# A change to a kernel

A Trainium2 kernel in Tile for eight cores. Each change is traced through the code before it is run; then its result is given, and at the end why.

## The inputs

From the reference program:

~~~python
kernel_name = 'mk_flamingo_gated_d1_seqx_r4_378b94'
~~~

The reference program's inputs, by name, type and shape, before any split over the cores:

~~~text
x: bfloat16 [16, 256, 256]
ctx_1024: bfloat16 [16, 256, 256]
g_xattn: bfloat16 [1]
g_ffn: bfloat16 [1]
L0_xattn_gamma_media: bfloat16 [256]
L0_xattn_beta_media: bfloat16 [256]
L0_xattn_gamma_lat: bfloat16 [256]
L0_xattn_beta_lat: bfloat16 [256]
L0_xattn_Wq: bfloat16 [256, 1024]
L0_xattn_bq: bfloat16 [1024]
L0_xattn_Wkv: bfloat16 [256, 2048]
L0_xattn_bkv: bfloat16 [2048]
L0_xattn_Wo: bfloat16 [1024, 256]
L0_xattn_bo: bfloat16 [256]
L0_ffn_Wg: bfloat16 [256, 8]
L0_ffn_bg: bfloat16 [8]
L0_ffn_W1: bfloat16 [8, 256, 1024]
L0_ffn_b1: bfloat16 [8, 1024]
L0_ffn_W2: bfloat16 [8, 1024, 256]
L0_ffn_b2: bfloat16 [8, 256]
~~~

## The kernel

This version passes the check below.

~~~python
import numpy as np
from concourse import bass, mybir
AF = mybir.ActivationFunctionType
OP = mybir.AluOpType
AX = mybir.AxisListType
BF = mybir.dt.bfloat16
F32 = mybir.dt.float32
EPS = 1e-5
H, DH, D, INNER, E, F = 8, 128, 256, 1024, 8, 1024
def input_shard_spec():
    s = (("core_a", "core_b", "hbm"), None, None)
    return {"x": s, "ctx_1024": s}
def kernel(tc, ins, outs):
    nc = tc.nc
    ins = {k: v[(slice(None),) * len(v.shape)] for k, v in ins.items()}
    x, ctx = ins["x"], ins["ctx_1024"]
    Wq, Wkv, Wo = ins["L0_xattn_Wq"], ins["L0_xattn_Wkv"], ins["L0_xattn_Wo"]
    W1, W2 = ins["L0_ffn_W1"], ins["L0_ffn_W2"]
    out = outs[0][:, :, :]
    ident_np = np.eye(128, dtype=np.float32)
    ident_d = nc.inline_tensor(ident_np, name="ident_c")
    iota_d = nc.inline_tensor(np.tile(np.arange(8, dtype=np.float32), (128, 1)), name="iota8_c")
    with (
        tc.sbuf_pool(name="const", bufs=1) as cp,
        tc.sbuf_pool(name="work", bufs=2) as wp,
    ):
        def load_tokens(src, name):
            t = cp.tile([128, 4, D], BF, name=name)
            v = src.flatten_outer_dims().rearrange("(n p) d -> p n d", p=128)
            nc.sync.dma_start(out=t[:], in_=v)
            return t
        xt = load_tokens(x, "xt")
        ct = load_tokens(ctx, "ct")
        ident = cp.tile([128, 128], F32, name="ident")
        nc.scalar.dma_start(out=ident[:], in_=ident_d[:])
        rows = cp.tile([128, 128], BF, name="rows")
        nc.vector.memset(rows[:], 0.0)
        R = {}
        r0 = 0
        for nm, n in (("L0_xattn_gamma_media", 2), ("L0_xattn_beta_media", 2), ("L0_xattn_gamma_lat", 2),
                      ("L0_xattn_beta_lat", 2), ("L0_xattn_bq", 8), ("L0_xattn_bkv", 16), ("L0_ffn_b1", 64)):
            src = ins[nm]
            src = src.flatten() if len(src.shape) > 1 else src
            nc.scalar.dma_start(out=rows[r0:r0 + n, :], in_=src.rearrange("(n p) -> n p", p=128))
            R[nm] = r0
            r0 += n
        wq = cp.tile([128, 2, INNER], BF, name="wq")
        nc.sync.dma_start(out=wq[:], in_=Wq.rearrange("(k p) n -> p k n", p=128))
        wkv = cp.tile([128, 2, 2 * INNER], BF, name="wkv")
        nc.sync.dma_start(out=wkv[:], in_=Wkv.rearrange("(k p) n -> p k n", p=128))
        wo = cp.tile([128, 8, D], BF, name="wo")
        nc.sync.dma_start(out=wo[:], in_=Wo.rearrange("(k p) n -> p k n", p=128))
        bo = cp.tile([1, D], BF, name="bo")
        nc.scalar.dma_start(out=bo[:], in_=ins["L0_xattn_bo"].rearrange("(o n) -> o n", o=1))
        ga = cp.tile([128, 2], BF, name="ga")
        nc.scalar.dma_start(out=ga[:, 0:1], in_=ins["g_xattn"].rearrange("(o n) -> o n", o=1).broadcast_to([128, 1]))
        nc.scalar.dma_start(out=ga[:, 1:2], in_=ins["g_ffn"].rearrange("(o n) -> o n", o=1).broadcast_to([128, 1]))
        bg = cp.tile([128, E], BF, name="bg")
        nc.scalar.dma_start(out=bg[:], in_=ins["L0_ffn_bg"].rearrange("(o n) -> o n", o=1).broadcast_to([128, E]))
        wg = cp.tile([128, 2, E], BF, name="wg")
        nc.scalar.dma_start(out=wg[:], in_=ins["L0_ffn_Wg"].rearrange("(k p) n -> p k n", p=128))
        b2 = cp.tile([E, D], BF, name="b2")
        nc.scalar.dma_start(out=b2[:], in_=ins["L0_ffn_b2"])
        iota8 = cp.tile([128, E], F32, name="iota8")
        nc.scalar.dma_start(out=iota8[:], in_=iota_d[:])
        w1, w2 = [], []
        for e in range(E):
            a = cp.tile([128, 2, F], BF, name=f"w1_{e}")
            nc.sync.dma_start(out=a[:], in_=W1[e].rearrange("(k p) n -> p k n", p=128))
            w1.append(a)
            b = cp.tile([128, 8, D], BF, name=f"w2_{e}")
            nc.sync.dma_start(out=b[:], in_=W2[e].rearrange("(k p) n -> p k n", p=128))
            w2.append(b)
        identb = cp.tile([128, 128], BF, name="identb")
        nc.vector.tensor_copy(identb[:], ident[:])
        ones = cp.tile([1, 128], BF, name="ones")
        nc.vector.memset(ones[:], 1.0)
        tg = cp.tile([128, 2], F32, name="tg")
        nc.scalar.activation(tg[:], ga[:], AF.Tanh)
        wgf = cp.tile([128, 2, E], F32, name="wgf")
        nc.gpsimd.tensor_copy(wgf[:], wg[:])
        bgf = cp.tile([128, E], F32, name="bgf")
        nc.gpsimd.tensor_copy(bgf[:], bg[:])
        cols = cp.tile([128, 128], F32, name="cols")
        x2 = cp.tile([128, 4, D], F32, name="x2")
        scale = DH ** -0.5
        def stats(src, mul, add, tag):
            st = wp.tile([128, 6], F32, name="st", bufs=4)
            nc.vector.bn_stats(st[:], src)
            mv = wp.tile([128, 2], F32, name="mv", bufs=4)
            nc.vector.bn_aggr(mv[:], st[:])
            r = wp.tile([128, 1], F32, name="rs", bufs=4)
            nc.vector.tensor_scalar(r[:], mv[:, 1:2], mul, add, OP.mult, OP.add)
            nc.scalar.activation(r[:], r[:], AF.Ln)
            nc.scalar.activation(r[:], r[:], AF.Exp, scale=-0.5)
            return mv, r
        with tc.sbuf_pool(name="att", bufs=1) as ap_, tc.sbuf_pool(name="awork", bufs=2) as awp:
            kvT = ap_.tile([128, 2, 1024], BF, name="kvT")
            qT = ap_.tile([128, H, 512], BF, name="qT")
            kT = ap_.tile([128, H, 1024], BF, name="kT")
            vv = ap_.tile([128, 8, INNER], BF, name="vv")
            oT = ap_.tile([128, H, 512], BF, name="oT")
            with tc.psum_pool(name="ps_a", bufs=2) as pp:
                pc = pp.tile([128, 128], BF, name="pt", tag="pt")
                nc.tensor.transpose(pc[:], rows[:], identb[:])
                nc.vector.tensor_copy(cols[:], pc[:])
                cs = cp.tile([128, 8], F32, name="cs")
                nc.vector.tensor_scalar(cs[:], cols[:, R["L0_xattn_bq"]:R["L0_xattn_bq"] + 8], scale, None, OP.mult)
                def col(nm, i):
                    return cols[:, R[nm] + i:R[nm] + i + 1]
                for b in range(2):
                    for which, src in (("lat", xt), ("media", ct)):
                        xh = wp.tile([128, 2, D], BF, name="xh", bufs=4)
                        for i in range(2):
                            n = 2 * b + i
                            if which == "lat":
                                mv, r = stats(src[:, n, :], 1.0 + EPS, EPS * EPS, "l")
                            else:
                                mv, r = stats(src[:, n, :], 1.0, EPS, "m")
                            nc.vector.tensor_scalar(xh[:, i, :], src[:, n, :], mv[:, 0:1], r[:], OP.subtract, OP.mult)
                        for k in range(2):
                            pt = pp.tile([128, 256], BF, name="pt", tag="pt")
                            for i in range(2):
                                nc.tensor.transpose(pt[:, i * 128:(i + 1) * 128], xh[:, i, k * 128:(k + 1) * 128], identb[:])
                            o = b * 512 + (256 if which == "lat" else 0)
                            nc.vector.tensor_scalar(kvT[:, k, o:o + 256], pt[:], col(f"L0_xattn_gamma_{which}", k),
                                                    col(f"L0_xattn_beta_{which}", k), OP.mult, OP.add)
            with (
                tc.psum_pool(name="ps_mm", bufs=2) as pmm,
                tc.psum_pool(name="ps_sim", bufs=3) as psim,
                tc.psum_pool(name="ps_pt", bufs=2) as ppt,
                tc.psum_pool(name="ps_o", bufs=1) as po,
            ):
                lat2 = kvT[:].rearrange("p k (b t) -> p k b t", b=2)
                flip = [0]
                def evac(dst, src, bias):
                    flip[0] ^= 1
                    if bias is None:
                        if flip[0]:
                            nc.scalar.copy(dst, src)
                        else:
                            nc.vector.tensor_copy(dst, src)
                    else:
                        if flip[0]:
                            nc.scalar.activation(dst, src, AF.Identity, bias=bias)
                        else:
                            nc.vector.tensor_scalar(dst, src, bias, None, OP.add)
                def proj_v(jt):
                    for c in range(2):
                        p = pmm.tile([128, 512], F32, name="mm", tag="mm")
                        for k in range(2):
                            nc.tensor.matmul(p[:], kvT[:, k, jt * 128:(jt + 1) * 128],
                                             wkv[:, k, INNER + c * 512:INNER + (c + 1) * 512], start=k == 0, stop=k == 1)
                        evac(vv[:, jt, c * 512:(c + 1) * 512], p[:], None)
                def proj_qk(h):
                    p = pmm.tile([128, 512], F32, name="mm", tag="mm")
                    for k in range(2):
                        nc.tensor.matmul(p[:], wq[:, k, h * 128:(h + 1) * 128], lat2[:, k, :, 256:512],
                                         start=k == 0, stop=k == 1)
                    nc.vector.tensor_scalar(qT[:, h, :], p[:], scale, cs[:, h:h + 1], OP.mult, OP.add)
                    for b in range(2):
                        p = pmm.tile([128, 512], F32, name="mm", tag="mm")
                        for k in range(2):
                            nc.tensor.matmul(p[:], wkv[:, k, h * 128:(h + 1) * 128], kvT[:, k, b * 512:(b + 1) * 512],
                                             start=k == 0, stop=k == 1)
                        evac(kT[:, h, b * 512:(b + 1) * 512], p[:], col("L0_xattn_bkv", h))
                def attend(b, h):
                    pt = ppt.tile([128, 4, 256], BF, name="ptT", tag="ptT")
                    for it in range(2):
                        s = psim.tile([128, 512], F32, name="sim", tag="sim")
                        q0 = b * 256 + it * 128
                        nc.tensor.matmul(s[:], qT[:, h, q0:q0 + 128], kT[:, h, b * 512:(b + 1) * 512], start=True, stop=True)
                        nm = wp.tile([128, 1], F32, name="nm", bufs=4)
                        nc.vector.tensor_reduce(nm[:], s[:], AX.X, OP.max, negate=True)
                        P = awp.tile([128, 512], BF, name="P", bufs=4)
                        sm = wp.tile([128, 1], F32, name="sm", bufs=4)
                        nc.scalar.activation(P[:], s[:], AF.Exp, bias=nm[:], accum_out=sm[:])
                        Pn = awp.tile([128, 512], BF, name="Pn", bufs=4)
                        rc = wp.tile([128, 1], F32, name="rc", bufs=4)
                        nc.vector.reciprocal(rc[:], sm[:])
                        nc.gpsimd.tensor_scalar(Pn[:], P[:], rc[:], None, OP.mult)
                        for j in range(4):
                            nc.tensor.transpose(pt[:, j, it * 128:(it + 1) * 128], Pn[:, j * 128:(j + 1) * 128], identb[:])
                    PT = awp.tile([128, 4, 256], BF, name="PT", bufs=3)
                    nc.vector.tensor_copy(PT[:], pt[:])
                    o = po.tile([128, 256], F32, name="o", tag="o")
                    for j in range(4):
                        nc.tensor.matmul(o[:], vv[:, b * 4 + j, h * 128:(h + 1) * 128], PT[:, j, :], start=j == 0, stop=j == 3)
                    nc.vector.tensor_scalar(oT[:, h, b * 256:(b + 1) * 256], o[:], col("L0_xattn_bkv", 8 + h), None, OP.add)
                def project_out(n):
                    p = pmm.tile([128, 512], F32, name="mm", tag="mm")
                    nc.tensor.matmul(p[:, 0:256], ones[:], bo[:], start=True, stop=False)
                    for h in range(H):
                        nc.tensor.matmul(p[:, 0:256], oT[:, h, n * 128:(n + 1) * 128], wo[:, h, :], start=False, stop=h == 7)
                    nc.vector.scalar_tensor_tensor(x2[:, n, :], p[:, 0:256], tg[:, 0:1], xt[:, n, :], OP.mult, OP.add)
                for jt in range(4):
                    proj_v(jt)
                for h in range(H):
                    proj_qk(h)
                    attend(0, h)
                    if h % 2 == 1:
                        proj_v(4 + h // 2)
                project_out(0)
                project_out(1)
                for h in range(H):
                    attend(1, h)
                project_out(2)
                project_out(3)
        with tc.sbuf_pool(name="ffn", bufs=1) as fp:
            xn = fp.tile([128, 4, D], F32, name="xn")
            xnT = fp.tile([128, 2, 512], F32, name="xnT")
            xnTb = fp.tile([128, 2, 512], BF, name="xnTb")
            wts = fp.tile([128, 4, E], F32, name="wts")
            acc = fp.tile([128, 4, D], F32, name="acc")
            with tc.psum_pool(name="ps_g", bufs=2) as pg:
                for n in range(4):
                    mv, r = stats(x2[:, n, :], 1.0, EPS, "f")
                    nc.vector.tensor_scalar(xn[:, n, :], x2[:, n, :], mv[:, 0:1], r[:], OP.subtract, OP.mult)
                    for k in range(2):
                        t = pg.tile([128, 128], F32, name="tt", tag="tt")
                        nc.tensor.transpose(t[:], xn[:, n, k * 128:(k + 1) * 128], ident[:])
                        nc.vector.tensor_copy(xnT[:, k, n * 128:(n + 1) * 128], t[:])
                        nc.scalar.copy(xnTb[:, k, n * 128:(n + 1) * 128], t[:])
                    g = pg.tile([128, E], F32, name="g", tag="g")
                    for k in range(2):
                        nc.tensor.matmul(g[:], xnT[:, k, n * 128:(n + 1) * 128], wgf[:, k, :], start=k == 0, stop=k == 1)
                    gs = wp.tile([128, E], F32, name="gs")
                    nc.vector.tensor_tensor(gs[:], g[:], bgf[:], OP.add)
                    nc.vector.tensor_scalar(gs[:], gs[:], 1.0 / (1.0 + 1e-6), None, OP.mult)
                    mx = wp.tile([128, 8], F32, name="mx")
                    ix = wp.tile([128, 8], mybir.dt.uint32, name="ix")
                    nc.vector.max(mx[:], gs[:])
                    nc.vector.max_index(ix[:], mx[:], gs[:])
                    ixf = wp.tile([128, 2], F32, name="ixf")
                    nc.vector.tensor_copy(ixf[:], ix[:, 0:2])
                    ev = wp.tile([128, 1], F32, name="ev")
                    nc.vector.tensor_tensor(ev[:], mx[:, 1:2], mx[:, 0:1], OP.subtract)
                    nc.scalar.activation(ev[:], ev[:], AF.Exp)
                    a = wp.tile([128, 2], F32, name="aw")
                    nc.vector.tensor_scalar(a[:, 1:2], ev[:], 1.0, None, OP.add)
                    nc.vector.reciprocal(a[:, 0:1], a[:, 1:2])
                    nc.vector.tensor_tensor(a[:, 1:2], a[:, 0:1], ev[:], OP.mult)
                    o1 = wp.tile([128, E], F32, name="o1")
                    nc.vector.tensor_scalar(o1[:], iota8[:], ixf[:, 0:1], a[:, 0:1], OP.is_equal, OP.mult)
                    o2 = wp.tile([128, E], F32, name="o2")
                    nc.vector.tensor_scalar(o2[:], iota8[:], ixf[:, 1:2], a[:, 1:2], OP.is_equal, OP.mult)
                    nc.vector.tensor_tensor(wts[:, n, :], o1[:], o2[:], OP.add)
                    wb = wp.tile([128, E], BF, name="wb")
                    nc.vector.tensor_copy(wb[:], wts[:, n, :])
                    wT = pg.tile([E, 128], BF, name="wT", tag="wT")
                    nc.tensor.transpose(wT[:], wb[:], identb[:])
                    wTs = wp.tile([E, 128], BF, name="wTs")
                    nc.vector.tensor_copy(wTs[:], wT[:])
                    pb = pg.tile([128, D], F32, name="pb", tag="pb")
                    nc.tensor.matmul(pb[:], wTs[:], b2[:], start=True, stop=True)
                    nc.vector.tensor_copy(acc[:, n, :], pb[:])
            with (
                tc.psum_pool(name="ps_h", bufs=4) as ph,
                tc.psum_pool(name="ps_y", bufs=4) as py,
            ):
                for e in range(E):
                    hT = wp.tile([128, 8, 512], BF, name="hT", bufs=2)
                    for m in range(8):
                        p = ph.tile([128, 512], F32, name="hp", tag="hp")
                        for k in range(2):
                            nc.tensor.matmul(p[:], w1[e][:, k, m * 128:(m + 1) * 128], xnTb[:, k, :], start=k == 0, stop=k == 1)
                        nc.scalar.activation(hT[:, m, :], p[:], AF.Silu, bias=col("L0_ffn_b1", e * 8 + m))
                    for n in range(4):
                        y = py.tile([128, D], F32, name="y", tag="y")
                        for m in range(8):
                            nc.tensor.matmul(y[:], hT[:, m, n * 128:(n + 1) * 128], w2[e][:, m, :], start=m == 0, stop=m == 7)
                        nc.vector.scalar_tensor_tensor(acc[:, n, :], y[:], wts[:, n, e:e + 1], acc[:, n, :], OP.mult, OP.add)
            mine = fp.tile([128, 4, D], BF, name="mine")
            every = fp.tile([128, 8, 4, D], BF, name="every")
            for n in range(4):
                nc.vector.scalar_tensor_tensor(mine[:, n, :], acc[:, n, :], tg[:, 1:2], x2[:, n, :], OP.mult, OP.add)
            with tc.collective(replica_groups=[list(range(8))], shared_outs=[every[:]], sems=1) as cc:
                (recv,) = cc.sems
                cc.remote_dma_broadcast_einops(every[:], mine[:], remote_sem=recv, repeat="R p n f -> S p R n f")
                cc.wait_inc(recv, 16, acquire=[every[:]])
            ov = out.flatten_outer_dims().rearrange("(r n p) d -> p (r n) d", p=128, n=4)
            nc.sync.dma_start(out=ov, in_=every[:].rearrange("p r n d -> p (r n) d"))
~~~

## The check

Each version is built for the chip and then run in the instruction-level simulator with its race detector on. The run must end, and the outputs must be finite and agree with the reference within bounds. A version can fail by a data race, a semaphore race, a deadlock, NaN or inf, wrong values, a read of memory that it has not written, or a refusal by the build. The simulator fills memory that was never written with NaN and refuses most reads of bytes that still belong to an earlier tile. Tile gives a tile its slot at its first write; tiles of one tag take their slots in the order in which the code first writes them, while other ready work may be reordered; a deadlock over slots is found when the kernel is built.

## Change 1, to the kernel above

~~~diff
--- before.py
+++ after.py
@@ -19,6 +19,13 @@
     out = outs[0][:, :, :]
     ident_np = np.eye(128, dtype=np.float32)
     ident_d = nc.inline_tensor(ident_np, name="ident_c")
+    F16 = mybir.dt.float16
+    iota1_d = nc.inline_tensor(np.tile(np.arange(1, 513, dtype=np.float16), (128, 1)), name="iota1_c")
+    tri_d = nc.inline_tensor(np.triu(np.ones((128, 128), np.float32), 1), name="tri_c")
+    tt = np.arange(128)
+    wrapA_d = nc.inline_tensor((tt[:, None] % 16 == tt[None, :] % 16).astype(np.float32), name="wrapA_c")
+    wrapB_d = nc.inline_tensor((tt[:, None] // 16 == np.arange(8)[None, :]).astype(np.float32), name="wrapB_c")
+    e512_d = nc.inline_tensor(np.tile(1024.0 * np.arange(8, dtype=np.float32), (128, 1)), name="e512_c")
     iota_d = nc.inline_tensor(np.tile(np.arange(8, dtype=np.float32), (128, 1)), name="iota8_c")
     with (
         tc.sbuf_pool(name="const", bufs=1) as cp,
@@ -63,6 +70,16 @@
         nc.scalar.dma_start(out=b2[:], in_=ins["L0_ffn_b2"])
         iota8 = cp.tile([128, E], F32, name="iota8")
         nc.scalar.dma_start(out=iota8[:], in_=iota_d[:])
+        iota1 = cp.tile([128, 512], F16, name="iota1")
+        nc.scalar.dma_start(out=iota1[:], in_=iota1_d[:])
+        tri = cp.tile([128, 128], F32, name="tri")
+        nc.scalar.dma_start(out=tri[:], in_=tri_d[:])
+        wrapA = cp.tile([128, 128], F32, name="wrapA")
+        nc.scalar.dma_start(out=wrapA[:], in_=wrapA_d[:])
+        wrapB = cp.tile([128, 8], F32, name="wrapB")
+        nc.scalar.dma_start(out=wrapB[:], in_=wrapB_d[:])
+        e512 = cp.tile([128, 8], F32, name="e512")
+        nc.scalar.dma_start(out=e512[:], in_=e512_d[:])
         w1, w2 = [], []
         for e in range(E):
             a = cp.tile([128, 2, F], BF, name=f"w1_{e}")
@@ -76,7 +93,11 @@
         ones = cp.tile([1, 128], BF, name="ones")
         nc.vector.memset(ones[:], 1.0)
         tg = cp.tile([128, 2], F32, name="tg")
-        nc.scalar.activation(tg[:], ga[:], AF.Tanh)
+        nc.scalar.preload_act_table_set("natural_log_exp_and_others")
+        nc.scalar.activation(tg[:], ga[:], AF.Exp, scale=2.0)
+        nc.vector.tensor_scalar(tg[:], tg[:], 1.0, None, OP.add)
+        nc.vector.reciprocal(tg[:], tg[:])
+        nc.vector.tensor_scalar(tg[:], tg[:], -2.0, 1.0, OP.mult, OP.add)
         wgf = cp.tile([128, 2, E], F32, name="wgf")
         nc.gpsimd.tensor_copy(wgf[:], wg[:])
         bgf = cp.tile([128, E], F32, name="bgf")
@@ -178,7 +199,7 @@
                         Pn = awp.tile([128, 512], BF, name="Pn", bufs=4)
                         rc = wp.tile([128, 1], F32, name="rc", bufs=4)
                         nc.vector.reciprocal(rc[:], sm[:])
-                        nc.gpsimd.tensor_scalar(Pn[:], P[:], rc[:], None, OP.mult)
+                        nc.vector.tensor_scalar(Pn[:], P[:], rc[:], None, OP.mult)
                         for j in range(4):
                             nc.tensor.transpose(pt[:, j, it * 128:(it + 1) * 128], Pn[:, j * 128:(j + 1) * 128], identb[:])
                     PT = awp.tile([128, 4, 256], BF, name="PT", bufs=3)
@@ -208,72 +229,156 @@
                 project_out(3)
         with tc.sbuf_pool(name="ffn", bufs=1) as fp:
             xn = fp.tile([128, 4, D], F32, name="xn")
+            xnb = fp.tile([128, 4, D], BF, name="xnb")
             xnT = fp.tile([128, 2, 512], F32, name="xnT")
-            xnTb = fp.tile([128, 2, 512], BF, name="xnTb")
-            wts = fp.tile([128, 4, E], F32, name="wts")
-            acc = fp.tile([128, 4, D], F32, name="acc")
-            with tc.psum_pool(name="ps_g", bufs=2) as pg:
+            xb = fp.tile([128, 4, D], F32, name="xb")
+            w12 = fp.tile([128, 4, 2], F32, name="w12")
+            pos1 = fp.tile([128, 4, E], F32, name="pos1")
+            cnt = fp.tile([128, E], mybir.dt.int32, name="cnt")
+            idx = fp.tile([128, 64], mybir.dt.uint16, name="idx")
+            trib = fp.tile([128, 128], BF, name="trib")
+            nc.gpsimd.tensor_copy(trib[:], tri[:])
+            onesb = fp.tile([128, 128], BF, name="onesb")
+            nc.gpsimd.memset(onesb[:], 1.0)
+            OH = fp.tile([128, 4, 2, E], F32, name="OH")
+            M = fp.tile([128, 4, E], BF, name="M")
+            with tc.psum_pool(name="ps_g", bufs=1) as pg:
+                g = pg.tile([128, 4, E], F32, name="g")
                 for n in range(4):
                     mv, r = stats(x2[:, n, :], 1.0, EPS, "f")
                     nc.vector.tensor_scalar(xn[:, n, :], x2[:, n, :], mv[:, 0:1], r[:], OP.subtract, OP.mult)
+                    nc.gpsimd.tensor_copy(xnb[:, n, :], xn[:, n, :])
+                    t = pg.tile([128, 2, 128], F32, name="tt", tag="tt", bufs=2)
                     for k in range(2):
-                        t = pg.tile([128, 128], F32, name="tt", tag="tt")
-                        nc.tensor.transpose(t[:], xn[:, n, k * 128:(k + 1) * 128], ident[:])
-                        nc.vector.tensor_copy(xnT[:, k, n * 128:(n + 1) * 128], t[:])
-                        nc.scalar.copy(xnTb[:, k, n * 128:(n + 1) * 128], t[:])
-                    g = pg.tile([128, E], F32, name="g", tag="g")
+                        nc.tensor.transpose(t[:, k, :], xn[:, n, k * 128:(k + 1) * 128], ident[:])
+                    nc.scalar.copy(xnT[:, :, n * 128:(n + 1) * 128], t[:])
                     for k in range(2):
-                        nc.tensor.matmul(g[:], xnT[:, k, n * 128:(n + 1) * 128], wgf[:, k, :], start=k == 0, stop=k == 1)
-                    gs = wp.tile([128, E], F32, name="gs")
-                    nc.vector.tensor_tensor(gs[:], g[:], bgf[:], OP.add)
-                    nc.vector.tensor_scalar(gs[:], gs[:], 1.0 / (1.0 + 1e-6), None, OP.mult)
-                    mx = wp.tile([128, 8], F32, name="mx")
-                    ix = wp.tile([128, 8], mybir.dt.uint32, name="ix")
-                    nc.vector.max(mx[:], gs[:])
-                    nc.vector.max_index(ix[:], mx[:], gs[:])
-                    ixf = wp.tile([128, 2], F32, name="ixf")
-                    nc.vector.tensor_copy(ixf[:], ix[:, 0:2])
-                    ev = wp.tile([128, 1], F32, name="ev")
-                    nc.vector.tensor_tensor(ev[:], mx[:, 1:2], mx[:, 0:1], OP.subtract)
-                    nc.scalar.activation(ev[:], ev[:], AF.Exp)
-                    a = wp.tile([128, 2], F32, name="aw")
-                    nc.vector.tensor_scalar(a[:, 1:2], ev[:], 1.0, None, OP.add)
-                    nc.vector.reciprocal(a[:, 0:1], a[:, 1:2])
-                    nc.vector.tensor_tensor(a[:, 1:2], a[:, 0:1], ev[:], OP.mult)
-                    o1 = wp.tile([128, E], F32, name="o1")
-                    nc.vector.tensor_scalar(o1[:], iota8[:], ixf[:, 0:1], a[:, 0:1], OP.is_equal, OP.mult)
-                    o2 = wp.tile([128, E], F32, name="o2")
-                    nc.vector.tensor_scalar(o2[:], iota8[:], ixf[:, 1:2], a[:, 1:2], OP.is_equal, OP.mult)
-                    nc.vector.tensor_tensor(wts[:, n, :], o1[:], o2[:], OP.add)
-                    wb = wp.tile([128, E], BF, name="wb")
-                    nc.vector.tensor_copy(wb[:], wts[:, n, :])
+                        nc.tensor.matmul(g[:, n, :], xnT[:, k, n * 128:(n + 1) * 128], wgf[:, k, :], start=k == 0, stop=k == 1)
+                gs = fp.tile([128, 4, E], F32, name="gs")
+                nc.vector.tensor_tensor(gs[:], g[:], bgf[:, None, :].broadcast_to([128, 4, E]), OP.add)
+                nc.vector.tensor_scalar(gs[:], gs[:], 1.0 / (1.0 + 1e-6), None, OP.mult)
+                mx = fp.tile([128, 4, 8], F32, name="mx")
+                ix = fp.tile([128, 4, 8], mybir.dt.uint32, name="ix")
+                for n in range(4):
+                    nc.vector.max(mx[:, n, :], gs[:, n, :])
+                for n in range(4):
+                    nc.vector.max_index(ix[:, n, :], mx[:, n, :], gs[:, n, :])
+                ixf = fp.tile([128, 4, 2], F32, name="ixf")
+                nc.vector.tensor_copy(ixf[:], ix[:, :, 0:2])
+                nc.vector.tensor_tensor(OH[:], iota8[:, None, None, :].broadcast_to([128, 4, 2, E]),
+                                        ixf[:, :, :, None].broadcast_to([128, 4, 2, E]), OP.is_equal)
+                nc.vector.tensor_tensor(M[:], OH[:, :, 0, :], OH[:, :, 1, :], OP.add)
+                C = pg.tile([128, 4, E], F32, name="C")
+                N = pg.tile([128, E], F32, name="N")
+                for n in range(4):
+                    nc.tensor.matmul(N[:], onesb[:], M[:, n, :], start=n == 0, stop=n == 3)
+                for n in range(4):
+                    for n2 in range(n):
+                        nc.tensor.matmul(C[:, n, :], onesb[:], M[:, n2, :], start=n2 == 0, stop=False)
+                    nc.tensor.matmul(C[:, n, :], trib[:], M[:, n, :], start=n == 0, stop=True)
+                nc.vector.tensor_scalar(cnt[:], N[:], 1.0, None, OP.max)
+                nc.vector.scalar_tensor_tensor(pos1[:], C[:], 1.0, M[:], OP.add, OP.mult)
+                ev = fp.tile([128, 4, 1], F32, name="ev")
+                nc.vector.tensor_tensor(ev[:], mx[:, :, 1:2], mx[:, :, 0:1], OP.subtract)
+                nc.scalar.activation(ev[:], ev[:], AF.Exp)
+                dn = fp.tile([128, 4, 1], F32, name="dn")
+                nc.vector.tensor_scalar(dn[:], ev[:], 1.0, None, OP.add)
+                nc.vector.reciprocal(w12[:, :, 0:1], dn[:])
+                nc.vector.tensor_tensor(w12[:, :, 1:2], w12[:, :, 0:1], ev[:], OP.mult)
+                nc.vector.tensor_scalar(w12[:], w12[:], tg[:, 1:2], None, OP.mult)
+                sl = fp.tile([128, 4, E], F32, name="sl")
+                nc.vector.scalar_tensor_tensor(sl[:], C[:], 2.0, e512[:, None, :].broadcast_to([128, 4, E]), OP.mult, OP.add)
+                so = fp.tile([128, 4, 2, E], F32, name="so")
+                nc.vector.tensor_tensor(so[:], OH[:], sl[:, :, None, :].broadcast_to([128, 4, 2, E]), OP.mult)
+                s12 = fp.tile([128, 4, 2], F32, name="s12")
+                nc.vector.tensor_reduce(s12[:], so[:], AX.X, OP.add)
+                rb = fp.tile([128, 4, 2, 8], F32, name="rb")
+                nc.vector.tensor_tensor(rb[:], wrapB[:, None, None, :].broadcast_to([128, 4, 2, 8]),
+                                        s12[:, :, :, None].broadcast_to([128, 4, 2, 8]), OP.mult)
+                pi = pg.tile([128, 64], F32, name="pi")
+                nc.tensor.matmul(pi[:], wrapA[:], rb[:].rearrange("p a b c -> p (a b c)"), start=True, stop=True)
+                nc.vector.tensor_copy(idx[:], pi[:])
+                wo2 = fp.tile([128, 4, 2, E], F32, name="wo2")
+                nc.vector.tensor_tensor(wo2[:], OH[:], w12[:, :, :, None].broadcast_to([128, 4, 2, E]), OP.mult)
+                wb = fp.tile([128, 4, E], BF, name="wb")
+                nc.vector.tensor_tensor(wb[:], wo2[:, :, 0, :], wo2[:, :, 1, :], OP.add)
+                for n in range(4):
                     wT = pg.tile([E, 128], BF, name="wT", tag="wT")
-                    nc.tensor.transpose(wT[:], wb[:], identb[:])
+                    nc.tensor.transpose(wT[:], wb[:, n, :], identb[:])
                     wTs = wp.tile([E, 128], BF, name="wTs")
                     nc.vector.tensor_copy(wTs[:], wT[:])
                     pb = pg.tile([128, D], F32, name="pb", tag="pb")
                     nc.tensor.matmul(pb[:], wTs[:], b2[:], start=True, stop=True)
-                    nc.vector.tensor_copy(acc[:, n, :], pb[:])
+                    nc.vector.tensor_tensor(xb[:, n, :], pb[:], x2[:, n, :], OP.add)
+            EN = mybir.EngineType
+            _, vals = nc.values_load_multi_w_load_instructions(cnt[0:1, 0:E], engines=[EN.PE, EN.Activation, EN.DVE], min_val=1, max_val=512, skip_runtime_bounds_check_because="counts of 512 tokens, clamped to at least 1")
+            ms = []
+            pe_s = [nc.tensor.shape_register(i) for i in range(E)]
+            ac_s = [nc.scalar.shape_register(i) for i in range(E)]
+            dp_s = [nc.vector.shape_register(i) for i in range(E)]
+            dx_s = [nc.vector.shape_register(E + i) for i in range(E)]
+            dy_s = [nc.vector.shape_register(2 * E + i) for i in range(E)]
+            moves = {"pe": [], "act": [], "dve": []}
+            for i in range(0, E, 4):
+                moves["pe"].append(nc.tensor.move_shape(pe_s[i:i + 4], [[(1, vals[j])] for j in range(i, i + 4)]))
+                moves["act"].append(nc.scalar.move_shape(ac_s[i:i + 4], [[(1, vals[j])] for j in range(i, i + 4)]))
+                moves["dve"].append(nc.vector.move_shape(dp_s[i:i + 4], [[(1, vals[j])] for j in range(i, i + 4)]))
+                moves["dve"].append(nc.vector.move_shape(dx_s[i:i + 4], [[(1, vals[j]), (512, 2)] for j in range(i, i + 4)]))
+                moves["dve"].append(nc.vector.move_shape(dy_s[i:i + 4], [[(2, vals[j]), (1, 2)] for j in range(i, i + 4)]))
+            def after(bi, eng):
+                for m in moves[eng]:
+                    tc.add_manual_dep(bi.ins, m.ins.name, mybir.DependencyInfo(mybir.DependencyClass.NoSync, mybir.DependencyReason.DATA), reason="shape")
+            yall = fp.tile([128, E, 512, 2], BF, name="yall")
+            mine = fp.tile([128, 4, D], BF, name="mine")
+            every = fp.tile([128, 8, 4, D], BF, name="every")
             with (
-                tc.psum_pool(name="ps_h", bufs=4) as ph,
-                tc.psum_pool(name="ps_y", bufs=4) as py,
+                tc.psum_pool(name="ps_x", bufs=1) as px,
+                tc.psum_pool(name="ps_h", bufs=3) as ph,
+                tc.psum_pool(name="ps_y", bufs=1) as py,
             ):
                 for e in range(E):
+                    xg = px.tile([128, 2, 512], F32, name="xg", tag="xg")
+                    Ps = []
+                    for n in range(4):
+                        Pm = wp.tile([128, 512], BF, name="Pm", bufs=8)
+                        after(nc.vector.tensor_scalar(Pm[:].shape_from_register(dp_s[e]), iota1[:].shape_from_register(dp_s[e]),
+                                                pos1[:, n, e:e + 1], None, OP.is_equal), "dve")
+                        Ps.append(Pm)
+                    for k in range(2):
+                        for n in range(4):
+                            after(nc.tensor.matmul(xg[:, k, :].shape_from_register(pe_s[e]), xnb[:, n, k * 128:(k + 1) * 128],
+                                             Ps[n][:].shape_from_register(pe_s[e]), start=n == 0, stop=n == 3), "pe")
+                    xs = wp.tile([128, 2, 512], BF, name="xs", bufs=2)
+                    after(nc.vector.tensor_copy(xs[:].shape_from_register(dx_s[e]), xg[:].shape_from_register(dx_s[e])), "dve")
                     hT = wp.tile([128, 8, 512], BF, name="hT", bufs=2)
                     for m in range(8):
                         p = ph.tile([128, 512], F32, name="hp", tag="hp")
                         for k in range(2):
-                            nc.tensor.matmul(p[:], w1[e][:, k, m * 128:(m + 1) * 128], xnTb[:, k, :], start=k == 0, stop=k == 1)
-                        nc.scalar.activation(hT[:, m, :], p[:], AF.Silu, bias=col("L0_ffn_b1", e * 8 + m))
-                    for n in range(4):
-                        y = py.tile([128, D], F32, name="y", tag="y")
+                            after(nc.tensor.matmul(p[:].shape_from_register(pe_s[e]), w1[e][:, k, m * 128:(m + 1) * 128],
+                                             xs[:, k, :].shape_from_register(pe_s[e]), start=k == 0, stop=k == 1), "pe")
+                        after(nc.scalar.activation(hT[:, m, :].shape_from_register(ac_s[e]), p[:].shape_from_register(ac_s[e]),
+                                             AF.Silu, bias=col("L0_ffn_b1", e * 8 + m)), "act")
+                    y = py.tile([128, 2, 512], F32, name="y", tag="y")
+                    for dm in range(2):
                         for m in range(8):
-                            nc.tensor.matmul(y[:], hT[:, m, n * 128:(n + 1) * 128], w2[e][:, m, :], start=m == 0, stop=m == 7)
-                        nc.vector.scalar_tensor_tensor(acc[:, n, :], y[:], wts[:, n, e:e + 1], acc[:, n, :], OP.mult, OP.add)
-            mine = fp.tile([128, 4, D], BF, name="mine")
-            every = fp.tile([128, 8, 4, D], BF, name="every")
-            for n in range(4):
-                nc.vector.scalar_tensor_tensor(mine[:, n, :], acc[:, n, :], tg[:, 1:2], x2[:, n, :], OP.mult, OP.add)
+                            after(nc.tensor.matmul(y[:, dm, :].shape_from_register(pe_s[e]), w2[e][:, m, dm * 128:(dm + 1) * 128],
+                                             hT[:, m, :].shape_from_register(pe_s[e]), start=m == 0, stop=m == 7), "pe")
+                    after(nc.vector.tensor_copy(yall[:, e].rearrange("p s k -> p (s k)").shape_from_register(dy_s[e]),
+                                          y[:].shape_from_register(dx_s[e])), "dve")
+            yg = fp.tile([128, 4, 2, 128, 2], BF, name="yg")
+            with tc.psum_pool(name="ps_c", bufs=2) as pcb:
+                for hf in range(2):
+                    nc.gpsimd.indirect_copy(yg[:, 2 * hf:2 * hf + 2].rearrange("p n c t k -> p (n c t) k"),
+                                            yall[:].rearrange("p e s k -> p (e s) k"), idx[:, hf * 32:(hf + 1) * 32],
+                                            i_know_this_is_slow=True)
+                for n in range(4):
+                    pt = pcb.tile([128, 2, D], BF, name="ct", tag="ct")
+                    for c in range(2):
+                        for k in range(2):
+                            nc.tensor.transpose(pt[:, c, k * 128:(k + 1) * 128], yg[:, n, c, :, k], identb[:])
+                    t1 = wp.tile([128, D], F32, name="t1")
+                    nc.vector.scalar_tensor_tensor(t1[:], pt[:, 0, :], w12[:, n, 0:1], xb[:, n, :], OP.mult, OP.add)
+                    nc.vector.scalar_tensor_tensor(mine[:, n, :], pt[:, 1, :], w12[:, n, 1:2], t1[:], OP.mult, OP.add)
             with tc.collective(replica_groups=[list(range(8))], shared_outs=[every[:]], sems=1) as cc:
                 (recv,) = cc.sems
                 cc.remote_dma_broadcast_einops(every[:], mine[:], remote_sem=recv, repeat="R p n f -> S p R n f")
~~~

### Trace

1. Hunks in order.
(a) Six inline constants: iota1 fp16 1..512, strict upper triangle, wrapA, wrapB, e512 = 1024·e.
(b) Five const tiles and their loads on the scalar queue.
(c) `tg` is built from Exp instead of Tanh, after a table preload.
(d) `Pn` moves from gpsimd to vector.
(e) Routing is rebuilt: all four token tiles at once, tiles `g`, `C`, `N`, `pi` in PSUM, counts in `cnt`, gather indices in `idx`; `wts`, `acc`, `xnTb` go.
(f) Counts are loaded into registers, and shape registers are set with manual dependencies.
(g) The expert loop gathers by a one-hot matmul, runs both FFN matmuls on `vals[e]` columns, and stores into `yall`.
(h) `indirect_copy` gathers back, then transposes and the weighted sum fill `mine`.

2. `tg`: exp(2g), plus 1, reciprocal, times -2 plus 1, gives 1 - 2/(e^{2g}+1), which is tanh g. The input is bf16 `ga`, loaded by the two DMAs above it. The Trainium skill (ScalarE: Activation LUTs) puts exp and ln together in `natural_log_exp_and_others`, so the preload names a set that serves Exp and also the later Ln/Exp in `stats`. Nothing changes in value beyond table error.

3. `nc.vector.tensor_scalar(Pn[:], P[:], rc[:], ...)`: all in SBUF, fp32 pointer scalar. It is a legal instruction; `rc` is written by vector just before and Tile adds the wait.

4. Space in PSUM. ps_g with bufs=1: g 1, tt 2, C 1, N 1, pi 1, wT 1, pb 1, sum 8 of 8 banks. It fits exactly. Expert phase: xg is 2·512·4 = 4096 bytes, 2 banks; hp 3; y 2; sum 7. ps_c: 2·256·2 = 1024 bytes, one bank, two slots. All fit.

5. Space in SBUF. The const pool is about 95 KB, work about 36 KB (hT 16384, Pm 8192, xs 4096, xh 4096, t1 2048), att plus awork 67584 bytes. That is about 199 KB in bytes against about 208 KiB. The ffn pool (yall 16384, every 16384, xn, xnT, xb and yg 4096 each, the rest smaller) stays below att plus awork. There is room of more than 10 KB.

6. Accumulation in `g`: four groups in one bank, `start=k == 0`. Does the start of group n=1 destroy group 0? Start clears bits, not data, and group 0 has both its k terms by then. Group n ends before n+1 begins in code order. The columns are disjoint.

7. `C`: n=0 is one `trib` matmul with start. n=1: `onesb` with M[0], start, then `trib` with M[1], no start, adds on its own columns. n=3: M[0] start, M[1], M[2], then tri with stop. tri[p,m] is 1 for m > p, and the matmul computes lhsT.T @ rhs, so row m gets the tokens p < m: an exclusive rank. `N` sums all four with ones, giving the count on each partition.

8. `pos1` = (C+1)·M, so a routed token has rank+1 in 1..512 and others 0. `Pm` compares iota1 (fp16, integers to 512 exact) with it; a 0 never matches. Each of columns 0..count-1 has exactly one 1 across the four tiles. For an expert with no tokens `cnt` is clamped to 1 and column 0 is all zero, hence finite output that no index selects.

9. Does `xg` hold the transposed tokens? lhsT is `xnb[:, n, k*128:...]` [tokens, 128 features], rhs is Pm [tokens, slots]; the result is [feature, slot], in bank k. Summation over n is one group per bank. The value equals one bf16 entry, so `xs` is exact.

10. Shapes. `dx_s` is (1,val),(512,2); `dy_s` is (2,val),(1,2). Copying y to yall maps slot s of half k, source 512k+s, to 2s+k. The last address for val=512 is 1023, inside the row of 1024. `xs` uses the same dx shape on both sides. Reads of `xg`, `hp`, `hT` and `y` never pass the count that wrote them, because PE, Activation and DVE shapes come from the same `vals[e]`. At e=0, a middle e=4 and e=7 the lists give their entries 0, 4 and 7, each set once in groups of four.

11. Could an instruction run before its shape register is set? `after` ties each one to every move of its own engine, and each engine's moves take values loaded from `cnt`. The dependency is without a semaphore but on the same queue, so issue order is what is needed. Limits on shape-register numbers (24 on vector) are not printed, and the Trainium skill does not say.

12. Expert tiles: `xg` and `y` have one slot each, freed by the vector copy in the same trip; Pm needs four per trip of eight slots. No cycle over slots arises: the first writes of `xg` and `y` in trip e+1 only need the vector copies of trip e.

13. Indices. s12 = 2·C + 1024·e for the chosen expert; at e=7, C=511 it is 8190, fits uint16, and fp32 carries it exactly. rb puts s12[t] in column t//16; wrapA sums t with t%16 == p%16, so pi[p, n, c, j] = s12[n, c] at token 16j + p%16. That is a wrapped list for each 16-partition core, matching the core width stated by the Trainium skill (GPSIMD Engine Reference). Each half uses 32 columns, 512 indices, and the output holds 2·2·128 = 512 pairs.

14. Unit of the index: is it elements or pairs? The factor 1024 per expert is the element stride of `yall` (512·2), and 2·C the element offset of a slot. As elements, 8190 + 1 = 8191 is the last of 8192. As pairs it would run out of bounds. The builtin's rule is not printed; the code is consistent with elements throughout.

15. `yall` is only partly written: for each e, count·2 elements. `indirect_copy` is given the whole `yall[:]`. Selected slots have rank < count, so every element actually gathered is written by trip e's copy. Whether the simulator inspects the whole operand is not shown in the code. No selected element is unwritten.

16. Operands. GpSimd touches only SBUF (yg, yall, idx, trib, onesb, xnb and others). Vector instructions take at most one PSUM input: `g`, `C`, `pb`, `pt` each pair with an SBUF operand. PSUM is written by TensorE only. The broadcast patterns have three free dims. fp32 transposes go to fp32, bf16 to bf16.

17. Final sum. w12 is multiplied by tg before `wo2`, so xb = x2 + tg·Σw·b2. pt[t, c, d] transposes yg[d, t] for both halves k with unit output. mine = pt0·w1 + pt1·w2 + xb, the same formula as before, with y rounded to bf16 once more, a small error. `idx` waits on `pi`; `mine` is fully written for n=0..3 before the broadcast, whose lines are unchanged.

18. Weighing: no fault follows from the printed lines. The riskiest new access is `indirect_copy` over `yall`; it closes by the rank bound `pos1`/`sl` both from `C`, and the copy with `dy_s[e]` covering count slots. What remains is the index unit, whole-operand checking, and shape-register rules. The version is expected to pass.

Verdict before the run: it passes the check (chance of passing: 68 in 100).

### Result

The version read memory that it had not written, or went out of bounds.

~~~text
concourse.bass_interp.WorkerFailure: Worker process crashed during simulation: 1 (exit code 1), 2 (exit code 1), 3 (exit code 1), 4 (exit code 1), 5 (exit code 1), 6 (exit code 1), 7 (exit code 1), 8 (exit code 1)
Worker 1 raised RuntimeError: Attempt to read data for sbuf tensor yall_1399 (id: 297) accessed memory that's potentially conflicting with
- kT_200 (line 121, id: 49)
- vv_201 (line 122, id: 50)
(The other workers' errors are in this exception's `raised`, and on stderr.)
~~~

## Trying a fix

The message says that a read of `yall` met bytes still belonging to `kT` and `vv`, tiles of the closed `att` pool. The only reader of `yall` is `indirect_copy`, added by the change, and its source operand is all of `yall[:]`. Step 15 left open whether the whole operand is inspected; the refusal shows that it likely is. The only writer is the copy under `dy_s[e]`, which fills `vals[e]` slots of 512 per expert. With 512 tokens and two choices each the counts add up to 1024, so at most 1031 of the 4096 slots are written after clamping. The rest keeps the older tiles' bytes. The repair must write every byte of `yall` before the loop. One memset does this and leaves the register-sized copies intact. The other partly filled tiles are read under matching counts.

~~~diff
--- before.py
+++ after.py
@@ -330,4 +330,5 @@
                     tc.add_manual_dep(bi.ins, m.ins.name, mybir.DependencyInfo(mybir.DependencyClass.NoSync, mybir.DependencyReason.DATA), reason="shape")
             yall = fp.tile([128, E, 512, 2], BF, name="yall")
+            nc.gpsimd.memset(yall[:], 0.0)
             mine = fp.tile([128, 4, D], BF, name="mine")
             every = fp.tile([128, 8, 4, D], BF, name="every")
~~~

The memset is the first write of `yall`, covers all 8192 elements per partition, and waits for the last uses of `kT` and `vv`. The expert copies then overwrite their slots after it, and both gathers read only written bytes. No space is added. What remains is a second fault that the first hid: the index unit of `indirect_copy`, or the ordering of register-shaped copies. The element arithmetic is consistent, so passing is likely. Chance of passing: 85 in 100.

The patched version passed the check.

The run confirms that one full write of `yall` is enough, and that the gathered values agree with the reference; the patched version was not run on a chip. The memset only quiets the check, since every selected slot was written before it too. The first expert's copy now waits for it. "before the loop" is no need: a memset of `yall[:, e]` before its copy would serve.

## Why change 1 failed

The deciding rule is the check's: most reads of bytes that still belong to an earlier tile are refused. The message, with the passing run on the same indices, shows that it covers more than the gathered elements. Before the change no `yall` existed, and `wts`, `acc` and `hT` were filled in full before use. The indices 2·C + 1024·e choose written ranks, so on a chip the result would not depend on the stale bytes.

The trace in hindsight. Step 15 reached the right place and left the deciding question open. It noted that `yall` is "only partly written" and that `indirect_copy` is given the whole `yall[:]`, and it rightly found every selected element written. Whether the whole operand is inspected was left as not shown.

Step 5 had `att` and `ffn` sharing space without drawing the consequence: pools in one region mean earlier tiles' bytes under `yall`.

Step 18 is the false one: it says of the read of `yall` that "it closes by the rank bound", which covers only the selected elements. It named "whole-operand checking" as open and still forecast a pass. The byte counts in step 5, the PSUM count in step 4 and the index arithmetic of step 13 recount correctly. That indices count elements, the open point of step 14, is stated by no printed line; the patched version passed the comparison of values with the same indices, which bears it out in the simulator. Step 10's bound holds for the register-shaped reads, but the gather has no such shape.

Two slips did not touch the verdict: step 1 counts six inline constants where the diff adds five, and step 16 gives every broadcast three free dims where those of `bgf` and `e512` have two.

To carry over. When a change fills a tile only up to runtime counts and then hands the whole tile to a gather, compare the bytes written with the full source operand, not with the elements the indices select, and see which released pool's bytes lie beneath.
